# A change to a kernel

A Trainium2 kernel in raw Bass. Each change is traced through the code before it is run; then its result is given, and at the end why.

## The inputs

From the reference program:

~~~python
kernel_name = 'mk_xattn_ffn_d2_seqx_r4_5eabf1'
~~~

The reference program's inputs, by name, type and shape:

~~~text
x: float32 [16, 256, 256]
ctx_1024: float32 [16, 256, 256]
mask_1x1xSxS2_if1: int32 [1, 1, 256, 256]
L0_xattn_Wq: float32 [256, 256]
L0_xattn_bq: float32 [256]
L0_xattn_Wk: float32 [256, 256]
L0_xattn_bk: float32 [256]
L0_xattn_Wv: float32 [256, 256]
L0_xattn_bv: float32 [256]
L0_xattn_Wo: float32 [256, 256]
L0_xattn_bo: float32 [256]
L0_ffn_router_w: float32 [256, 16]
L0_ffn_router_b: float32 [16]
L0_ffn_gate_up_proj: float32 [16, 256, 512]
L0_ffn_gate_up_bias: float32 [16, 512]
L0_ffn_down_proj: float32 [16, 256, 256]
L0_ffn_down_bias: float32 [16, 256]
L1_xattn_Wq: float32 [256, 256]
L1_xattn_bq: float32 [256]
L1_xattn_Wk: float32 [256, 256]
L1_xattn_bk: float32 [256]
L1_xattn_Wv: float32 [256, 256]
L1_xattn_bv: float32 [256]
L1_xattn_Wo: float32 [256, 256]
L1_xattn_bo: float32 [256]
L1_ffn_w_gate: int32 [768, 256]
L1_ffn_w_up: int32 [768, 256]
L1_ffn_w_down: int32 [256, 768]
~~~

## The kernel

This version passes the check below. Parts that the changes do not touch are left out, as marked.

~~~python
from contextlib import ExitStack
import numpy as np
import concourse.bass as bass
from concourse import mybir
ALU = mybir.AluOpType
ACT = mybir.ActivationFunctionType
F32 = mybir.dt.float32
F32R = mybir.dt.float32r
F16 = mybir.dt.float16
BF16 = mybir.dt.bfloat16
I32 = mybir.dt.int32
U32 = mybir.dt.uint32
AX_X = mybir.AxisListType.X
P = 128
D = 256
KC = D // P
TOKENS = 4096
H = 16
E = 16
DH = D // H
UNIT = 256
UNITS = TOKENS // UNIT
QT = UNIT // P
# ... lines 24 to 36 left out
def attention(nc, tag, x_in, x_out, ctx_t, w, masks, query_rows, key_rows):
    with ExitStack() as ctx:
        def sb(name, shape, dt=F32):
            return ctx.enter_context(nc.sbuf_tensor(f"{tag}_{name}", shape, dt))
# ... lines 41 to 48 left out
        ps_s = ctx.enter_context(nc.psum_tensor(f"{tag}_ps_s", [P, 2, QT, UNIT], F32))
        ps_t = ctx.enter_context(nc.psum_tensor(f"{tag}_ps_t", [P, 2, QT, UNIT], F32))
        ps_o = ctx.enter_context(nc.psum_tensor(f"{tag}_ps_o", [P, 2, 2, UNIT], F32))
        ps_a = ctx.enter_context(nc.psum_tensor(f"{tag}_ps_a", [P, 2, UNIT], F32))
# ... lines 53 to 57 left out
        wo = sb("wo", [P, 2, 4, D], F32R)
# ... lines 59 to 64 left out
        if masks:
            mraw = sb("mraw", [P, 2, QT, UNIT], I32)
            mbias = sb("mbias", [P, 2, QT, UNIT], BF16)
        half = sb("half", [P, QT])
        xin = sb("xin", [P, 2, QT, D])
        xbo = sb("xbo", [P, 2, QT, D])
# ... lines 71 to 75 left out
        v1 = sb("v1", [P, 2, QT, H, 32])
        stats = sb("stats", [P, QT, 6])
        mv = sb("mv", [P, QT, 2])
        rstd = sb("rstd", [P, QT])
        xn = sb("xn", [P, QT, D])
# ... lines 81 to 83 left out
        mx = sb("mx", [P, QT, H])
        mt = sb("mt", [H, 2, UNIT], F16)
        pt = sb("pt", [P, 8, QT, span])
        rec = sb("rec", [P, UNIT])
        recs = sb("recs", [P, UNIT])
        an = sb("an", [P, 2, UNIT])
        ahi = sb("ahi", [P, 4, UNIT], F32R)
        alo = sb("alo", [P, 4, UNIT], F32R)
        yout = sb("yout", [P, 2, QT, D])
# ... lines 93 to 102 left out
        weights = [(w[name], dst, w_raw[:, 2 * n:2 * n + (4 if name == "wo" else 2)], scale if name == "wq" else 1.0)
                   for n, (name, dst) in enumerate((("wq", wq), ("wk", wk), ("wv", wv), ("wo", wo)))]
        def load_unit(sp, u, b):
            for q, view in enumerate(x_in(u)):
                sp.dma_start(xin[:, b, q], view).then_inc(x_loaded[b], 16)
            sp.dma_start(cin[:, b], ctx_t(u)).then_inc(ctx_loaded[b], 16)
        with nc.Block() as block:
            @block.sync
            def _(sp):
                for n, (src, dst, raw, by) in enumerate(weights):
# ... lines 113 to 127 left out
            def _(act):
                for n, (src, dst, raw, by) in enumerate(weights):
# ... lines 130 to 142 left out
            def _(dve):
                nc.vector.memset(ks[:], 0.0).then_inc(ks_set, 1)
                for n, (src, dst, raw, by) in enumerate(weights):
# ... lines 146 to 152 left out
        c1 = CREDIT
        stats_done = sem("stats_done"); mv_done = sem("mv_done"); rs1 = sem("rs1"); rstd_done = sem("rstd_done")
        xn_done = sem("xn_done"); xt_done = sem("xt_done"); xhi_done = sem("xhi_done"); xlo_done = sem("xlo_done")
        chi_done = sem("chi_done"); clo_done = sem("clo_done"); xbo_done = sem("xbo_done")
# ... lines 157 to 160 left out
        ml_done = sem("ml_done"); m_stacked = sem("m_stacked")
        st_done = sem("st_done"); exp_done = sem("exp_done"); pv_done = sem("pv_done")
        rec_done = sem("rec_done"); recs_done = sem("recs_done"); an_done = sem("an_done")
        ahi_done = sem("ahi_done"); alo_done = sem("alo_done"); alo3_done = sem("alo3_done"); wo_done = sem("wo_done"); y_done = sem("y_done")
        stored = [sem("stored0"), sem("stored1")]
        counters = {
            "act": [xhi_done, qh_done, kh_done, mh_done, exp_done, ahi_done],
            "dve": [stats_done, mv_done, xlo_done, ql_done, kl_done, v1_done, max_done, ml_done,
                    rec_done, recs_done, an_done, alo3_done, y_done],
# ... lines 170 to 183 stand in the diff
        with nc.Block() as block:
            @block.sync
            def _(sp):
                def load(u, b):
                    sp.wait_ge(xn_done, c1 + 2 * (u - 1))
                    sp.wait_ge(xbo_done, c1 + u - 1)
                    sp.sem_inc(apart, 1)
# ... lines 191 to 197 stand in the diff
                            sp.sem_inc(apart, 1)
                        for n in (0, 2, 1):
                            sp.wait_ge(ql_done if n == 1 else qh_done, c1 + u + 3)
                            sp.dma_start(qs[32 * n:32 * n + 32, b].rearrange("d (j m) t -> d j (m t)", m=2),
                                         nat[:, n % 2].rearrange("p m t -> p (m t)")).then_inc(qs_stacked, 16)
                        for n in (0, 1, 2):
# ... lines 204 to 208 left out
                                             ).then_inc(ks_stacked, 16)
                    if s:
                        for i, done in ((0, mh_done), (1, ml_done)):
                            sp.wait_ge(done, c1 + u + 2)
                            row = rows_s + 2 * i
                            sp.dma_start(qs[row:row + 2, 1 - b], mt[:, i, :]).then_inc(m_stacked, 16)
# ... lines 215 to 241 stand in the diff
                    if not p:
                        for g in range(3 if t else 0):
                            part_low(g)
                        return
                    n = u + 2
# ... lines 247 to 249 left out
                    nc.gpsimd.tensor_scalar(rstd[:], mv[:, :, 1], EPS, None, ALU.add).then_inc(rs1, 1)
# ... lines 251 to 255 left out
                    for q in range(QT):
# ... lines 257 to 267 left out
                    pool.wait_ge(y_done, c1 + n - 1)
                    for q in range(QT):
                        last = nc.gpsimd.tensor_tensor(xbo[:, b, q], xin[:, b, q], bo[:], ALU.add)
                    last.then_inc(xbo_done, 1)
                run_units(pool, step)
# ... lines 273 to 279 stand in the diff
                        nc.scalar.activation(pt[:, h % 8], ps_t[:, h % 2, :, 0:span], ACT.Exp).then_inc(exp_done, 1)
                    def part_high(g):
                        act.wait_ge(an_done, c1 + 4 * u + g + 1)
                        act.wait_ge(wo_done, c1 + u)
                        nc.scalar.copy(ahi[:, g], an[:, g % 2]).then_inc(ahi_done, 1)
                    def project_high(part, done, ps, bias, high_done):
# ... lines 286 to 289 left out
                        for m in range(2):
                            last = nc.scalar.activation(nat[:, part, m], ps[:, m], ACT.Identity, bias=bias[:, m:m + 1])
                        last.then_inc(high_done, 1)
                    for step_h in range(H + LAG):
                        if t and step_h < H:
                            exps(step_h)
                        if p and step_h == 8:
                            act.wait_ge(xt_done, c1 + u + 3)
                            act.wait_ge(q_done, c1 + u + 2)
                            nc.scalar.copy(xhi[:], ps_a[:]).then_inc(xhi_done, 1)
                        if p and step_h == 12:
                            project_high(0, q_done, ps_a, bq, qh_done)
                        if p and step_h == 14:
                            project_high(2, k_done, ps_b, bk, kh_done)
                        if t and step_h in (7, 11, 15):
                            part_high((step_h - 7) // 4)
                    if s:
                        act.wait_ge(mtr_done, c1 + u + 2)
                        if t:
                            act.wait_ge(m_stacked, 32 * (u + 1))
                        nc.scalar.activation(mt[:, 0, :], ps_a[0:H, 0, :], ACT.Copy, scale=1.0 / MSTEP).then_inc(mh_done, 1)
                    if t:
                        part_high(3)
                run_units(act, step)
# ... lines 314 to 329 stand in the diff
                            dve.wait_ge(alo_done, c1 + 3 * u)
                            dve.wait_ge(alo3_done, c1 + u)
                        else:
                            dve.wait_ge(alo_done, c1 + 3 * u + g - 1)
                        nc.vector.tensor_tensor(an[:, g % 2], ps_o[:, g % 2, g // 2], recs[:], ALU.mult).then_inc(an_done, 1)
                    def project_low(part, hi_done, ps, bias, stacked, lo_done):
# ... lines 336 to 338 left out
                        for m in range(2):
                            last = nc.vector.scalar_tensor_tensor(nat[:, part, m], ps[:, m], bias[:, m:m + 1],
                                                                  nat[:, part - 1, m], ALU.add, ALU.subtract)
                        last.then_inc(lo_done, 1)
                    for step_h in range(H + LAG):
                        h = step_h - LAG
# ... lines 345 to 349 left out
                        if p and step_h == 1:
                            dve.wait_ge(x_loaded[b], (n - b) * 16 + 32)
                            for q in range(QT):
                                nc.vector.bn_stats(stats[:, q], xin[:, b, q]).then_inc(stats_done, 1)
                            for q in range(QT):
# ... lines 355 to 358 left out
                        if p and step_h == 10:
                            dve.wait_ge(xhi_done, c1 + n + 1)
                            dve.wait_ge(q_done, c1 + n)
                            nc.vector.tensor_tensor(xlo[:], ps_a[:], xhi[:].bitcast(F32), ALU.subtract).then_inc(xlo_done, 1)
                        if p and step_h == 13:
# ... lines 364 to 371 stand in the diff
                            dve.wait_ge(m_stacked, 32 * (u + 1))
# ... lines 373 to 379 stand in the diff
                        dve.wait_ge(v_done, c1 + n + 1)
                        if t:
                            dve.wait_ge(pv_done, c1 + 4 * u + 4)
                        for q in range(QT):
                            last = nc.vector.tensor_tensor(v1[:, b, q, :, 0:DH],
# ... lines 385 to 399 stand in the diff
                start(pe, counters["pe"])
                def three(out, pairs):
                    ops = [(x, y) for ah, al, bh, bl in pairs for x, y in ((ah, bh), (ah, bl), (al, bh))]
# ... lines 403 to 409 stand in the diff
                        pe.wait_ge(an_done, c1 + 4 * u + g - 1)
                        for kt in range(QT):
                            for j in range(4):
                                h = 4 * g + j
                                out = ps_o[32 * j:32 * j + 32, g % 2, g // 2]
# ... lines 415 to 417 left out
                                else:
                                    last = nc.tensor.matmul(out, v1[:, b, kt, h], pt[:, h % 8, kt],
                                                            start=kt == 0, stop=kt == QT - 1, tile_position=(0, 32 * j))
                        last.then_inc(pv_done, 1)
                    for step_h in range(H + LAG):
                        if t and step_h < H:
                            h = step_h
# ... lines 425 to 428 left out
                            for k in range(QT):
                                if masks:
                                    nc.tensor.matmul(ps_t[:, h % 2, k], ident16[:], mbias[:, 1, k], start=True, stop=False)
                                seen = slice(k * P, k * P + P) if kinds else slice(0, UNIT)
# ... lines 433 to 439 left out
                        if s and step_h >= LAG:
                            h = step_h - LAG
# ... lines 442 to 445 left out
                            pe.wait_ge(max_done, c1 + 16 * (u + 1) + h - 1)
                            for q in range(QT):
                                if masks:
                                    nc.tensor.matmul(ps_s[:, h % 2, q], ident16[:], mbias[:, 0, q], start=True, stop=False)
                                seen = slice(q * P, q * P + P) if kinds else slice(0, UNIT)
# ... lines 451 to 456 stand in the diff
                            pe.wait_ge(xn_done, c1 + 2 * n + 2)
                            pe.wait_ge(y_done, c1 + u)
                            pe.wait_ge(ml_done, c1 + u + 1)
                            for q in range(QT):
                                for c in range(KC):
                                    last = nc.tensor.transpose(ps_a[:, c, q * P:q * P + P], xn[:, q, c * P:c * P + P], ident[:])
                            last.then_inc(xt_done, 1)
                        if p and step_h == 11:
                            pe.wait_ge(xlo_done, c1 + n + 1)
                            for m in range(2):
                                cols = slice(m * P, m * P + P)
                                last = three(ps_a[:, m], [(wq[:, 0, c, cols], wq[:, 1, c, cols], xhi[:, c], xlo[:, c]) for c in range(KC)])
                            last.then_inc(q_done, 1)
                        if p and step_h == 13:
                            pe.wait_ge(clo_done, c1 + n + 1)
                            pe.wait_ge(v1_done, c1 + n)
                            for m in range(2):
                                cols = slice(m * P, m * P + P)
                                last = three(ps_b[:, m], [(wk[:, 0, c, cols], wk[:, 1, c, cols], chi[:, b, c], clo[:, b, c]) for c in range(KC)])
                            last.then_inc(k_done, 1)
                    if s:
                        pe.wait_ge(max_done, c1 + 16 * (u + 1) + 16)
                        pe.wait_ge(ql_done, c1 + n + 1 if p else c1 + n)
                        pe.wait_ge(y_done, c1 + u)
                        for q in range(QT):
                            last = nc.tensor.transpose(ps_a[0:H, 0, q * P:q * P + P], mx[:, q, :], ident[:])
                        last.then_inc(mtr_done, 1)
                    if p:
                        pe.wait_ge(kl_done, c1 + n + 1)
                        for q in range(QT):
# ... lines 487 to 503 stand in the diff
    T = TOKENS // P
    C = 4
    CH = T // C
    K = 4
    R = SLOT_ROWS
# ... lines 509 to 512 left out
    with ExitStack() as ctx:
        def sb(name, shape, dt=F32):
            return ctx.enter_context(nc.sbuf_tensor(f"ex_{name}", shape, dt))
        def sem(name):
            return ctx.enter_context(nc.semaphore(f"ex_{name}"))
# ... lines 518 to 527 left out
        with ExitStack() as rctx:
            def rt(name, shape, dt=F32):
                return rctx.enter_context(nc.sbuf_tensor(f"rt_{name}", shape, dt))
            def rsem(name):
                return rctx.enter_context(nc.semaphore(f"rt_{name}"))
# ... lines 533 to 554 left out
            def chunks(eng, step):
                with eng.Fori(0, CH // 2 - 1) as r:
# ... lines 557 to 560 left out
            with nc.Block() as block:
# ... lines 562 to 576 left out
                    def step(u, r, b, more):
                        if more:
                            sp.wait_ge(xn_done, u * C + C)
                            load(u + 2, b)
                        for n in range(2 if more or b == 0 else 0):
                            sp.wait_ge(w_lo, u * 4 + 2 * n + 2)
                            sp.sem_inc(apart, 1)
                            load_weights(u * 2 + n + 2, n)
                        sp.wait_ge(hi_done, u + 1)
                        sp.sem_inc(apart, 1)
                        sp.wait_ge(lo_done, CREDIT + u + 1)
                        sp.sem_inc(apart, 1)
                        sp.dma_start(rows_dram[bass.ds(u * C * P, C * P), :].rearrange("(q p) d -> p q d", p=P),
                                     xh[:, b].rearrange("p q a d -> p q (a d)")).then_inc(h_stored[b], 16)
# ... lines 591 to 594 left out
                def _(pool):
# ... lines 596 to 611 left out
                    def step(u, r, b, more):
                        pool.wait_ge(mv_done, u * C + C)
                        pool.sem_inc(apart, 1)
                        nc.gpsimd.tensor_scalar(rstd[:], mv[:, :, 1], EPS, None, ALU.add).then_inc(var_done, 1)
                        pool.wait_ge(var_done, u + 1)
                        nc.gpsimd.tensor_tensor(rstd[:], rstd[:], half[:], ALU.pow).then_inc(rstd_done, 1)
                        pool.wait_ge(hi_done, u + 1)
                        nc.gpsimd.tensor_tensor(xh[:, b, :, 1], xn[:, b], xh[:, b, :, 0], ALU.subtract).then_inc(lo_done, 1)
# ... lines 620 to 622 left out
                def _(dve):
# ... lines 624 to 627 left out
                    nc.vector.tensor_scalar(g_bias[:, :, 2:4], g_bias[:, :, 2:4], WS, None, ALU.add)
                    dve.sem_inc(lg_added, CREDIT)
                    def choose(u, b):
                        dve.wait_ge(lg_done, CREDIT + u + 1)
                        nc.vector.tensor_tensor(logits[:], ps_l[:, b, 0:C * E].rearrange("p (q e) -> p q e", e=E),
                                                rb[:].unsqueeze(1).to_broadcast([P, C, E]), ALU.add).then_inc(lg_added, 1)
# ... lines 634 to 669 left out
                    with dve.Fori(1, CH // 2) as r:
# ... lines 671 to 675 left out
                    def step(u, r, b, more):
                        for n in range(2):
                            e = u * 2 + n
                            act.wait_ge(w_loaded[n], u * 32 + 32)
                            nc.scalar.activation(gu_hi[:, bass.ds(e, 1)].rearrange("p o c n -> p (o c) n"), raw[:, n, 0:KC], ACT.Copy, scale=WS).then_inc(w_hi, 1)
                            nc.scalar.activation(dn_hi[:, bass.ds(e, 1)].rearrange("p o c n -> p (o c) n"), raw[:, n, KC].rearrange("p (c n) -> p c n", c=KC), ACT.Copy, scale=WS).then_inc(w_hi, 1)
                        act.wait_ge(xn_done, u * C + C)
                        act.wait_ge(h_stored[b], r * 16 + 16)
                        nc.scalar.copy(xh[:, b, :, 0], xn[:, b]).then_inc(hi_done, 1)
                        act.wait_ge(xt_done, CREDIT + u + 1)
                        nc.scalar.copy(xt[:], ps_x[:]).then_inc(xt_copied, 1)
# ... lines 687 to 693 left out
                    def step(u, r, b, more):
                        pe.wait_ge(xn_done, u * C + C)
                        for q in range(C):
                            for c in range(KC):
                                last = nc.tensor.transpose(ps_x[:, c, q * P:q * P + P], xn[:, b, q, c * P:c * P + P], ident[:])
                        last.then_inc(xt_done, 1)
                        pe.wait_ge(xt_copied, u + 1)
                        pe.wait_ge(lg_added, CREDIT + u - 1)
                        for q in range(C):
                            for c in range(KC):
                                last = nc.tensor.matmul(ps_l[:, b, q * E:q * E + E], xt[:, c, q * P:q * P + P], rw[:, c], start=c == 0, stop=c == KC - 1)
                        last.then_inc(lg_done, 1)
# ... lines 706 to 720 left out
            with nc.Block() as block:
                @block.vector
                def _(dve):
# ... lines 724 to 736 left out
                    then(nc.vector.reciprocal(total[:], total[:]))
# ... lines 738 to 743 left out
                    then(nc.vector.tensor_tensor_scan(upto[:].rearrange("p e t -> p (e t)"), carry[:].rearrange("p e t -> p (e t)"),
                                                      prod[:, 0:T // K].rearrange("p a k e -> p (a k e)"), 0.0, ALU.mult, ALU.add))
# ... lines 746 to 748 left out
                    then(nc.vector.tensor_tensor_scan(end[:], one_e[:], tiles[:], 0.0, ALU.mult, ALU.add))
# ... lines 750 to 752 left out
                    then(nc.vector.tensor_tensor(rank[:], rank[:], ps_r[:, 1].rearrange("p (t e) -> p t e", e=E), ALU.add))
                    then(nc.vector.tensor_tensor(rank[:], rank[:], first[:].unsqueeze(1).to_broadcast([P, T, E]), ALU.add))
# ... lines 755 to 776 left out
                    then(nc.vector.tensor_scalar(tokenf[:], ps_t[:, 0:NH], float(TOKENS // 2), None, ALU.add))
# ... lines 778 to 804 left out
        with ExitStack() as cctx:
            def cb(name, shape, dt=F32):
                return cctx.enter_context(nc.sbuf_tensor(f"cp_{name}", shape, dt))
            def csem(name):
                return cctx.enter_context(nc.semaphore(f"cp_{name}"))
# ... lines 810 to 817 left out
            yout = cb("yout", [P, 2, 2, D])
            idx_set = csem("idx_set"); xt_done = csem("xt_done"); xt_copied = csem("xt_copied"); gu_done = csem("gu_done")
            gate_done = csem("gate_done"); up_done = csem("up_done"); upg_done = csem("upg_done"); sg_done = csem("sg_done")
            act_done = csem("act_done"); ahi_done = csem("ahi_done"); alo_done = csem("alo_done")
            y_done = csem("y_done"); y_copied = csem("y_copied")
            gathered = [csem("gathered0"), csem("gathered1")]; stored = [csem("stored0"), csem("stored1")]
            def run(eng, counts, step):
                for s in counts:
                    eng.sem_inc(s, CREDIT)
                for i in range(-3, 2):
                    step(i, i % 2)
                with eng.Fori(1, TILES // 2 - 2) as r:
# ... lines 830 to 833 left out
            def live(i, ahead):
                return not isinstance(i, int) or 0 <= i + ahead < TILES
# ... lines 836 to 845 left out
            with nc.Block() as block:
                @block.sync
                def _(sp):
                    def step(i, b):
                        if live(i, -2):
                            sp.wait_ge(y_copied, at(i - 2))
                            sp.sem_inc(apart, 1)
                            sp.dma_start(y_dram[bass.ds((i - 2) * R, R), :].rearrange("(q p) d -> p q d", p=P), yout[:, b]).then_inc(stored[b], 16)
                    for s in stored:
                        sp.sem_inc(s, PAIR_CREDIT)
                    run(sp, [], step)
                    for b in range(2):
                        sp.wait_ge(stored[b], at_store(TILES - 2 + b, b))
                @block.gpsimd
                def _(pool):
                    def step(i, b):
                        if live(i, 3):
                            n = 1 - b
                            pool.wait_ge(idx_set, at(i + 3))
                            pool.wait_ge(xt_done, at(i + 1))
                            pool.sem_inc(apart, 1)
                            for h in range(2):
                                nc.gpsimd.indirect_dma_start(rows[:, n, h], None, rows_dram[:, :],
                                                             bass.IndirectOffsetOnAxis(ap=slot_token[:, n, h:h + 1], axis=0)).then_inc(gathered[n], 16)
                        if live(i, 0):
                            pool.wait_ge(ahi_done, at(i))
                            pool.wait_ge(y_done, at(i - 2))
                            nc.gpsimd.tensor_tensor(a_lo[:, b], act_f[:, b], a_hi[:, b], ALU.subtract).then_inc(alo_done, 1)
                    run(pool, [alo_done], step)
                @block.vector
                def _(dve):
                    def step(i, b):
                        if live(i, 3):
                            n = 1 - b
                            if live(i, 1):
                                dve.wait_ge(gathered[n], at_gather(i + 1, n))
                            nc.vector.tensor_copy(slot_token[:, n], token[:, bass.ds(i * 2 + 6, 2)]).then_inc(idx_set, 1)
                        if live(i, 0):
                            e = expert_of(i, mybir.EngineType.DVE)
                            dve.wait_ge(gu_done, at(i))
                            for m in range(2):
                                nc.vector.tensor_scalar(gate[:, b, m], ps_g[:, b, m], g_bias[:, bass.ds(e, 1), m], LIMIT * WS, ALU.add, ALU.min).then_inc(gate_done, 1)
                            for m in range(2):
                                nc.vector.tensor_scalar(up[:, b, m], ps_g[:, b, 2 + m], g_bias[:, bass.ds(e, 1), 2 + m], (1 - LIMIT) * WS, ALU.add, ALU.max).then_inc(up_done, 1)
                            dve.wait_ge(up_done, at(i, 2))
                            nc.vector.scalar_tensor_tensor(up[:, b], up[:, b], (1 + LIMIT) * WS, gate[:, b], ALU.min, ALU.mult).then_inc(upg_done, 1)
                            dve.wait_ge(upg_done, at(i))
                            dve.wait_ge(sg_done, at(i))
                            dve.wait_ge(alo_done, at(i - 2))
                            nc.vector.scalar_tensor_tensor(act_f[:, b], up[:, b], 1.0 / (WS * WS), sg[:, b], ALU.mult, ALU.mult).then_inc(act_done, 1)
                    run(dve, [idx_set, gate_done, up_done, upg_done, act_done], step)
                @block.scalar
                def _(act):
                    def step(i, b):
                        if live(i, 1):
                            act.wait_ge(xt_done, at(i + 1))
                            act.wait_ge(gu_done, at(i - 1))
                            nc.scalar.copy(xt[:, 1 - b], ps_x[:, 1 - b]).then_inc(xt_copied, 1)
                        if live(i, 0):
                            act.wait_ge(gate_done, at(i, 2))
                            act.wait_ge(act_done, at(i - 2))
                            nc.scalar.activation(sg[:, b], gate[:, b], ACT.Sigmoid, scale=ALPHA / WS).then_inc(sg_done, 1)
                            act.wait_ge(act_done, at(i))
                            act.wait_ge(y_done, at(i - 2))
                            nc.scalar.copy(a_hi[:, b], act_f[:, b]).then_inc(ahi_done, 1)
                        if live(i, -2):
                            act.wait_ge(y_done, at(i - 2))
                            act.wait_ge(stored[b], at_store(i - 4, b))
                            nc.scalar.activation(yout[:, b], ps_y[:, b], ACT.Copy, scale=1.0 / WS).then_inc(y_copied, 1)
                    run(act, [xt_copied, sg_done, ahi_done, y_copied], step)
                @block.tensor
                def _(pe):
                    def step(i, b):
                        if live(i, 1):
# ... lines 920 to 922 left out
                            for part in range(2):
                                for c in range(KC):
                                    for h in range(2):
                                        last = nc.tensor.transpose(ps_x[:, n, part, c, h * P:h * P + P], rows[:, n, h, part * D + c * P:part * D + c * P + P], ident16[:])
                            last.then_inc(xt_done, 1)
                        if live(i, 0):
# ... lines 929 to 933 left out
                            for m in range(4):
                                ops = [(wt, part, c) for c in range(KC) for wt, part in ((gu_hi, 0), (gu_hi, 1), (gu_lo, 0))]
                                for n, (wt, part, c) in enumerate(ops):
                                    last = nc.tensor.matmul(ps_g[:, b, m], wt[:, bass.ds(e, 1), c, m * P:m * P + P].rearrange("p o n -> p (o n)"),
                                                            xt[:, b, part, c], start=n == 0, stop=n == len(ops) - 1)
                            last.then_inc(gu_done, 1)
                        if live(i, -2):
                            e = expert_of(i - 2, mybir.EngineType.PE)
                            pe.wait_ge(alo_done, at(i - 2))
                            pe.wait_ge(y_copied, at(i - 4))
                            for h in range(2):
                                ops = [(a, wt, c) for c in range(KC) for a, wt in ((a_hi, dn_hi), (a_hi, dn_lo), (a_lo, dn_hi))]
                                for n, (a, wt, c) in enumerate(ops):
                                    last = nc.tensor.matmul(ps_y[:, b, h], a[:, b, c, h * P:h * P + P], wt[:, bass.ds(e, 1), c].rearrange("p o n -> p (o n)"),
                                                            start=n == 0, stop=n == len(ops) - 1)
                            last.then_inc(y_done, 1)
                    run(pe, [xt_done, gu_done, y_done], step)
        with ExitStack() as mctx:
            def mb(name, shape, dt=F32):
                return mctx.enter_context(nc.sbuf_tensor(f"cb_{name}", shape, dt))
            def msem(name):
                return mctx.enter_context(nc.semaphore(f"cb_{name}"))
# ... lines 956 to 960 left out
            stored = [msem("stored0"), msem("stored1")]
            slot_set = msem("slot_set"); sc_set = msem("sc_set"); sct_done = msem("sct_done"); sct_copied = msem("sct_copied"); bias_done = msem("bias_done"); added = msem("added")
            def tiles_of(eng, counts, step):
                for s in counts:
                    eng.sem_inc(s, CREDIT)
                step(0, 0, True)
                step(1, 1, True)
                with eng.Fori(1, T // 2) as r:
                    for b in range(2):
                        step(r * 2 + b, b, False)
            with nc.Block() as block:
                @block.sync
                def _(sp):
                    def load(t, b):
                        sp.dma_start(xin[:, b], x_in[bass.ds(t * P, P), :]).then_inc(x_loaded[b], 16)
                    def store(t, b):
                        sp.wait_ge(added, t * 5 + (CREDIT + 5))
                        sp.sem_inc(apart, 1)
                        sp.dma_start(x_out[bass.ds(t * P, P), :], acc[:, b]).then_inc(stored[b], 16)
                    for b in range(2):
                        load(b, b)
                    with sp.Fori(0, T // 2 - 1) as r:
# ... lines 983 to 987 left out
                    for b in range(2):
                        sp.wait_ge(stored[b], 8 * T)
                @block.gpsimd
                def _(pool):
                    def step(t, b, fresh):
                        pool.wait_ge(slot_set, t + (CREDIT + 1))
                        pool.wait_ge(added, t * 5 + (CREDIT - 5))
                        pool.sem_inc(apart, 1)
                        for k in range(K):
                            nc.gpsimd.indirect_dma_start(picked[:, b, k], None, y_dram[:, :],
                                                         bass.IndirectOffsetOnAxis(ap=slot[:, b, k:k + 1], axis=0)).then_inc(picked_done[b], 16)
                    tiles_of(pool, [], step)
                @block.vector
                def _(dve):
                    def set_slots(t, b):
                        nc.vector.tensor_copy(slot[:, b], pos[:, bass.ds(t, 1)].rearrange("p o k -> p (o k)")).then_inc(slot_set, 1)
                    def step(t, b, last):
                        dve.wait_ge(x_loaded[b], (t - b) * 8 + 16)
                        dve.wait_ge(bias_done, t + (CREDIT + 1))
                        if not (isinstance(t, int) and t < 2):
                            dve.wait_ge(stored[b], (t - b) * 8)
                        nc.vector.tensor_tensor(acc[:, b], xin[:, b], ps_d[:, b, 0:D], ALU.add).then_inc(added, 1)
                        dve.wait_ge(picked_done[b], (t - b) * 32 + 64)
                        for k in range(K):
                            dve.wait_ge(added, t * 5 + (CREDIT + 1 + k))
                            nc.vector.scalar_tensor_tensor(acc[:, b], picked[:, b, k], wts[:, bass.ds(t, 1), k], acc[:, b], ALU.mult, ALU.add).then_inc(added, 1)
                        if not last:
                            set_slots(t + 2, b)
# ... lines 1016 to 1021 left out
                    with dve.Fori(1, T // 2 - 1) as r:
# ... lines 1023 to 1028 left out
                    def step(t, b, fresh):
                        act.wait_ge(sct_done, t + (CREDIT - 1))
                        nc.scalar.copy(sc[:, b], scores[:, bass.ds(t, 1)].rearrange("p o e -> p (o e)")).then_inc(sc_set, 1)
                        act.wait_ge(sct_done, t + (CREDIT + 1))
                        act.wait_ge(bias_done, t + (CREDIT - 1))
                        nc.scalar.copy(sct[:, b], ps_s[0:E, b, 0:P]).then_inc(sct_copied, 1)
# ... lines 1035 to 1037 left out
                    def step(t, b, fresh):
                        pe.wait_ge(sc_set, t + (CREDIT + 1))
                        pe.wait_ge(sct_copied, t + (CREDIT - 1))
                        nc.tensor.transpose(ps_s[0:E, b, 0:P], sc[:, b], ident[:]).then_inc(sct_done, 1)
                        pe.wait_ge(sct_copied, t + (CREDIT + 1))
                        pe.wait_ge(added, t * 5 + (CREDIT - 5))
                        nc.tensor.matmul(ps_d[:, b, 0:D], sct[:, b], d_bias[:], start=True, stop=True).then_inc(bias_done, 1)
                    tiles_of(pe, [sct_done, bias_done], step)
def gated_ffn(nc, x_in, x_out, w):
    U = 512
    UN = TOKENS // U
    QT = U // P
    HC = 768 // P
    S = float(np.float32(1.0 / 127.0))
    with ExitStack() as ctx:
        def sb(name, shape, dt=F32):
            return ctx.enter_context(nc.sbuf_tensor(f"ff_{name}", shape, dt))
        def sem(name):
            return ctx.enter_context(nc.semaphore(f"ff_{name}"))
# ... lines 1057 to 1064 left out
        ident = sb("ident", [P, P]); half = sb("half", [P, QT])
        xin = sb("xin", [P, 2, QT, D])
        xres = sb("xres", [P, 2, QT, D])
        stats = sb("stats", [P, QT, 6]); mv = sb("mv", [P, QT, 2]); rstd = sb("rstd", [P, QT])
        xn = sb("xn", [P, QT, D])
# ... lines 1070 to 1072 left out
        yout = sb("yout", [P, 2, QT, D])
# ... lines 1074 to 1079 left out
        with nc.Block() as block:
# ... lines 1081 to 1093 left out
            def _(act):
                for n, (hi, lo) in enumerate(parts):
# ... lines 1096 to 1105 left out
            def _(dve):
                for n, (hi, lo) in enumerate(parts):
# ... lines 1108 to 1113 left out
        c1 = CREDIT
# ... lines 1115 to 1118 left out
        hlo_done = sem("hlo_done"); y_done = sem("y_done"); out_done = sem("out_done")
        stored = [sem("stored0"), sem("stored1")]
        counters = {
# ... lines 1122 to 1124 left out
            "pe": [xt_done, gu_done, y_done],
        }
        def start(eng, sems):
            for s in sems:
                eng.sem_inc(s, CREDIT)
        def run_units(eng, step):
            step(-1, 1, True, False, False)
            step(0, 0, True, True, False)
            with eng.Fori(0, UN // 2 - 1) as r:
                step(r * 2 + 1, 1, True, True, True)
                step(r * 2 + 2, 0, True, True, True)
            step(UN - 1, 1, False, True, True)
            step(UN, 0, False, False, True)
        with nc.Block() as block:
            @block.sync
            def _(sp):
                def step(u, b, more, here, d):
                    if more:
                        sp.wait_ge(xn_done, c1 + 4 * (u + 1))
                        sp.dma_start(xin[:, b], x_in(u + 2)).then_inc(x_loaded[b], 16)
                    if here:
                        sp.wait_ge(out_done, c1 + 4 * (u - 1))
                        sp.dma_start(xres[:, b], x_in(u)).then_inc(res_loaded[b], 16)
                    if d:
                        sp.wait_ge(out_done, c1 + 4 * u)
                        sp.dma_start(x_out(u - 1), yout[:, 1 - b]).then_inc(stored[1 - b], 16)
                for b in range(2):
                    sp.sem_inc(stored[b], 16)
# ... lines 1153 to 1160 left out
                for b in range(2):
                    sp.wait_ge(stored[b], 16 + 16 * (UN // 2))
            @block.gpsimd
            def _(pool):
                start(pool, counters["pool"])
                def step(u, b, n, g, d):
                    def low(j):
                        pool.wait_ge(hhi_done, c1 + 6 * u + j + 1)
                        nc.gpsimd.tensor_tensor(hlo[:, b, j], hf[:, j % 2], hhi[:, b, j].bitcast(F32), ALU.subtract).then_inc(hlo_done, 1)
                    for j in range(HC):
                        if g:
                            low(j)
                        if n and j == 0:
                            pool.wait_ge(mv_done, c1 + 4 * (u + 1) + 4)
                            pool.wait_ge(xn_done, c1 + 4 * (u + 1))
                            pool.sem_inc(apart, 1)
                            nc.gpsimd.tensor_scalar(rstd[:], mv[:, :, 1], EPS, None, ALU.add).then_inc(rs1, 1)
                            pool.wait_ge(rs1, c1 + u + 2)
                            nc.gpsimd.tensor_tensor(rstd[:], rstd[:], half[:], ALU.pow).then_inc(rstd_done, 1)
                run_units(pool, step)
            @block.scalar
            def _(act):
                start(act, counters["act"])
                def step(u, b, n, g, d):
# ... lines 1185 to 1188 left out
                    def high(j):
                        act.wait_ge(hf_done, c1 + 6 * u + j + 1)
                        if j == 0:
                            act.wait_ge(y_done, c1 + 4 * (u - 1))
# ... lines 1193 to 1207 left out
            def _(dve):
                start(dve, counters["dve"])
                def step(u, b, n, g, d):
                    m = u + 1
                    for j in range(HC):
# ... lines 1213 to 1235 left out
                        if d and j >= 2:
                            t = j - 2
                            dve.wait_ge(y_done, c1 + 4 * (u - 1) + t + 1)
                            if t == 0:
                                dve.wait_ge(res_loaded[1 - b], (u - 1 - (1 - b)) * 8 + 16)
                                if isinstance(u, int):
                                    if (u - 1) // 2 > 0:
                                        dve.wait_ge(stored[1 - b], 16 + 16 * ((u - 1) // 2))
                                else:
                                    dve.wait_ge(stored[1 - b], 16 + (u - 1 - (1 - b)) * 8)
                            nc.vector.scalar_tensor_tensor(yout[:, 1 - b, t], ps_y[:, t % 2, 0:D], S * S, xres[:, 1 - b, t],
                                                           ALU.mult, ALU.add).then_inc(out_done, 1)
                run_units(dve, step)
            @block.tensor
            def _(pe):
                start(pe, counters["pe"])
                def step(u, b, n, g, d):
                    for j in range(HC):
# ... lines 1254 to 1263 left out
                        if d and 1 <= j <= 4:
# ... lines 1265 to 1267 left out
                            toks = slice((j - 1) * P, j * P)
# ... lines 1269 to 1272 left out
                            last.then_inc(y_done, 1)
# ... lines 1274 to 1312 left out
def layout(i):
# ... lines 1314 to 1326 left out
    for layer in ("L0", "L1"):
# ... lines 1328 to 1331 left out
        wo = np.zeros((H, 2, DH, D), np.float32)
# ... lines 1333 to 1357 left out
~~~

## The check

Each version is built for the chip and then run in the instruction-level simulator with its race detector on. The run must end, and the outputs must be finite and agree with the reference within bounds. A version can fail by a data race, a semaphore race, a deadlock, NaN or inf, wrong values, a read of memory that it has not written, or a refusal by the build. The simulator fills memory that was never written with NaN and refuses most reads of bytes that still belong to an earlier tile.

## Change 1, to the kernel above

~~~diff
--- before.py
+++ after.py
@@ -170,14 +170,16 @@
             "pool": [rs1, rstd_done, xn_done, chi_done, clo_done, xbo_done, alo_done],
             "pe": [xt_done, q_done, k_done, v_done, s_done, mtr_done, st_done, pv_done, wo_done],
         }
-        def run_units(eng, step):
-            step(-2, 0, False, False, True)
-            step(-1, 1, False, True, True)
-            with eng.Fori(0, UNITS // 2 - 1) as r:
-                step(r * 2, 0, True, True, True)
-                step(r * 2 + 1, 1, True, True, True)
-            step(UNITS - 2, 0, True, True, False)
-            step(UNITS - 1, 1, True, False, False)
+        def run_units(eng, step, ahead=2):
+            def peeled(u):
+                step(u, u % 2, 0 <= u < UNITS, 0 <= u + 1 < UNITS, u + 2 < UNITS, 0 <= u - 1)
+            for u in range(-2, 2):
+                peeled(u)
+            with eng.Fori(1, (UNITS - ahead) // 2) as r:
+                for b in range(2):
+                    step(r * 2 + b, b, True, True, True, True)
+            for u in range(UNITS - ahead, UNITS + 1):
+                peeled(u)
         def start(eng, sems):
             for s in sems:
                 eng.sem_inc(s, CREDIT)
@@ -191,7 +193,11 @@
                     sp.wait_ge(clo_done, c1 + u - 1)
                     sp.sem_inc(apart, 1)
                     load_unit(sp, u, b)
-                def step(u, b, t, s, p):
+                def step(u, b, t, s, p, o):
+                    if o:
+                        sp.wait_ge(y_done, c1 + u)
+                        for q, view in enumerate(x_out(u - 1)):
+                            sp.dma_start(view, yout[:, 1 - b, q]).then_inc(stored[1 - b], 16)
                     if p:
                         if t:
                             sp.wait_ge(st_done, c1 + 16 * u + 16)
@@ -215,27 +221,15 @@
                     if p:
                         if not isinstance(u, int) or u + 4 < UNITS:
                             load(u + 4, b)
-                    if t:
-                        sp.wait_ge(y_done, c1 + u + 1)
-                        for q, view in enumerate(x_out(u)):
-                            sp.dma_start(view, yout[:, b, q]).then_inc(stored[b], 16)
                 for b in range(2):
                     sp.sem_inc(stored[b], 16)
-                step(-2, 0, False, False, True)
-                step(-1, 1, False, True, True)
-                with sp.Fori(0, UNITS // 2 - 2) as r:
-                    step(r * 2, 0, True, True, True)
-                    step(r * 2 + 1, 1, True, True, True)
-                step(UNITS - 4, 0, True, True, True)
-                step(UNITS - 3, 1, True, True, True)
-                step(UNITS - 2, 0, True, True, False)
-                step(UNITS - 1, 1, True, False, False)
+                run_units(sp, step, 4)
                 for b in range(2):
                     sp.wait_ge(stored[b], 16 + 32 * (UNITS // 2))
             @block.gpsimd
             def _(pool):
                 start(pool, counters["pool"])
-                def step(u, b, t, s, p):
+                def step(u, b, t, s, p, o):
                     def part_low(g):
                         pool.wait_ge(ahi_done, c1 + 4 * u + g + 1)
                         nc.gpsimd.tensor_tensor(alo[:, g], an[:, g % 2], ahi[:, g].bitcast(F32), ALU.subtract).then_inc(alo_done, 1)
@@ -273,7 +267,7 @@
             @block.scalar
             def _(act):
                 start(act, counters["act"])
-                def step(u, b, t, s, p):
+                def step(u, b, t, s, p, o):
                     def exps(h):
                         act.wait_ge(st_done, c1 + 16 * u + h + 1)
                         act.wait_ge(pv_done, c1 + 4 * u + h // 4 - 1)
@@ -314,16 +308,19 @@
             @block.vector
             def _(dve):
                 start(dve, counters["dve"])
-                def step(u, b, t, s, p):
+                def step(u, b, t, s, p, o):
                     n = u + 2
-                    def normalise(g):
+                    def invert(g, part):
                         dve.wait_ge(pv_done, c1 + 4 * u + g + 1)
                         dve.wait_ge(recs_done, c1 + 4 * u + g)
-                        nc.vector.reciprocal(rec[:], ps_o[:, g % 2, g // 2]).then_inc(rec_done, 1)
-                        dve.wait_ge(rec_done, c1 + 4 * u + g + 1)
+                        cols = slice(part * P, part * P + P)
+                        nc.vector.reciprocal(rec[:, cols], ps_o[:, g % 2, g // 2, cols]).then_inc(rec_done, 1)
+                    def spread(g):
+                        dve.wait_ge(rec_done, c1 + 8 * u + 2 * g + 2)
                         dve.wait_ge(an_done, c1 + 4 * u + g)
                         dve.sem_inc(apart, 1)
                         nc.vector.stream_shuffle(recs[:], rec[:], [16 + i % 16 for i in range(32)]).then_inc(recs_done, 1)
+                    def weigh(g):
                         dve.wait_ge(recs_done, c1 + 4 * u + g + 1)
                         dve.wait_ge(ahi_done, c1 + 4 * u + g - 1)
                         if g < 2:
@@ -364,8 +361,21 @@
                             project_low(1, qh_done, ps_a, bq, qs_stacked, ql_done)
                         if p and step_h == 15:
                             project_low(3, kh_done, ps_b, bk, ks_stacked, kl_done)
-                        if t and step_h in (6, 10, 14):
-                            normalise((step_h - 6) // 4)
+                        if t and step_h >= 6:
+                            g = (step_h - 6) // 4
+                            if step_h % 4 == 2:
+                                invert(g, 0)
+                            elif step_h % 4 == 3:
+                                invert(g, 1)
+                            elif step_h % 4 == 0:
+                                spread(g)
+                            else:
+                                weigh(g)
+                        if o and step_h == 3:
+                            dve.wait_ge(wo_done, c1 + u)
+                            dve.wait_ge(xbo_done, c1 + u)
+                            dve.wait_ge(stored[1 - b], (u - 2 + b) * 16 + 16)
+                            nc.vector.tensor_tensor(yout[:, 1 - b], ps_a[:], xbo[:, 1 - b], ALU.add).then_inc(y_done, 1)
                     if s:
                         dve.wait_ge(mh_done, c1 + u + 2)
                         if t:
@@ -373,7 +383,10 @@
                         nc.vector.scalar_tensor_tensor(mt[:, 1, :], ps_a[0:H, 0, :], 1.0 / MSTEP, mt[:, 0, :],
                                                        ALU.mult, ALU.subtract).then_inc(ml_done, 1)
                     if t:
-                        normalise(3)
+                        invert(3, 0)
+                        invert(3, 1)
+                        spread(3)
+                        weigh(3)
                         dve.wait_ge(ahi_done, c1 + 4 * u + 4)
                         nc.vector.tensor_tensor(alo[:, 3], an[:, 1], ahi[:, 3].bitcast(F32), ALU.subtract).then_inc(alo3_done, 1)
                     if p:
@@ -385,15 +398,6 @@
                                                            ps_b[:, q].rearrange("p (h d) -> p h d", d=DH),
                                                            bv[:].rearrange("p (h d) -> p h d", d=DH), ALU.add)
                         last.then_inc(v1_done, 1)
-                    if t:
-                        dve.wait_ge(wo_done, c1 + u + 1)
-                        dve.wait_ge(xbo_done, c1 + u + 1)
-                        if isinstance(u, int):
-                            if u >= 2:
-                                dve.wait_ge(stored[b], 16 + 32 * (u // 2))
-                        else:
-                            dve.wait_ge(stored[b], 16 + (u - b) * 16)
-                        nc.vector.tensor_tensor(yout[:, b], ps_a[:], xbo[:, b], ALU.add).then_inc(y_done, 1)
                 run_units(dve, step)
             @block.tensor
             def _(pe):
@@ -403,7 +407,7 @@
                     for i, (x, y) in enumerate(ops):
                         last = nc.tensor.matmul(out, x, y, start=i == 0, stop=i == len(ops) - 1)
                     return last
-                def step(u, b, t, s, p):
+                def step(u, b, t, s, p, o):
                     n = u + 2
                     def values(g):
                         pe.wait_ge(exp_done, c1 + 16 * u + 4 * g + 4)
@@ -451,6 +455,17 @@
                                 last = nc.tensor.matmul(ps_s[:, h % 2, q, 0:span], qs[0:rows_s, 1 - b, h // 2, q * P:q * P + P],
                                                         ks[0:rows_s, 1 - b, key_head, seen], start=not masks, stop=True)
                             last.then_inc(s_done, 1)
+                        if o and step_h == 2:
+                            pe.wait_ge(ml_done, c1 + u + 1 if t else c1 + u)
+                            pe.wait_ge(alo_done, c1 + 3 * u)
+                            for q in range(QT):
+                                toks = slice(q * P, q * P + P)
+                                for g in range(4):
+                                    if g == 3 and q == 0:
+                                        pe.wait_ge(alo3_done, c1 + u)
+                                    for i, (x, y) in enumerate(((ahi, 0), (ahi, 1), (alo, 0))):
+                                        last = nc.tensor.matmul(ps_a[:, q], x[:, g, toks], wo[:, y, g], start=g + i == 0, stop=g + i == 5)
+                            last.then_inc(wo_done, 1)
                         if t and step_h == H + LAG - 1:
                             values(3)
                         if p and step_h == 7:
@@ -487,17 +502,6 @@
                             toks = slice(q * P, q * P + P)
                             last = three(ps_b[:, q], [(chi[:, b, c, toks], clo[:, b, c, toks], wv[:, 0, c], wv[:, 1, c]) for c in range(KC)])
                         last.then_inc(v_done, 1)
-                    if t:
-                        pe.wait_ge(ml_done, c1 + u + 2 if s else c1 + u + 1)
-                        pe.wait_ge(alo_done, c1 + 3 * u + 3)
-                        for q in range(QT):
-                            toks = slice(q * P, q * P + P)
-                            for g in range(4):
-                                if g == 3 and q == 0:
-                                    pe.wait_ge(alo3_done, c1 + u + 1)
-                                for i, (x, y) in enumerate(((ahi, 0), (ahi, 1), (alo, 0))):
-                                    last = nc.tensor.matmul(ps_a[:, q], x[:, g, toks], wo[:, y, g], start=g + i == 0, stop=g + i == 5)
-                        last.then_inc(wo_done, 1)
                 run_units(pe, step)
         clear(nc, sems)
 def routed_experts(nc, x_in, x_out, w):
~~~

### Trace

1. Hunks in order.
 - `run_units`: peeled units -2..1, `Fori(1, (UNITS - ahead) // 2)`, peeled tail through unit 16; new flag `o`.
 - SP: the store of `yout` moves to the front of the next step (`o`, `x_out(u - 1)`, `stored[1 - b]`); the loop becomes `run_units(sp, step, 4)`.
 - Pool and ACT: signature only.
 - DVE: `normalise` becomes `invert` (two halves of `rec`, `rec_done` twice), `spread` (`recs`) and `weigh` (`an`), spread over step_h 6 to 17. The `yout` add moves to step_h 3 of the next step.
 - DVE tail: the four calls for g = 3; the old `yout` block goes, with its `wo_done`, `xbo_done` and `stored` waits.
 - PE: the `wo` product into `ps_a` moves to step_h 2 of the next step.

2. Trips. Engines with ahead=2 run u = -2, -1, 0, 1, then r = 1..6 giving 2..13, then 14, 15, 16. SP with ahead=4 runs -2..1, r = 1..5 giving 2..11, then 12..16. At u = 16 only `o` is true; at u = 1 `o` is first true; at u = 0, `t`, `s` and `p` are all true. `load(u + 4, b)` last runs at u = 11 (unit 15), and the integer test stops it from 12 on. The trips cover every unit once.

3. Is the `stored` count right? For v = u-1 in buffer 1-b, earlier stores on that buffer number v//2, each worth 32, over a credit of 16. At u = 1, b = 1: (1-2+1)*16+16 = 16, the credit. At u = 4, b = 0: v = 3, one earlier unit, and 2*16+16 = 48 = 16+32. At u = 16, b = 0: 14*16+16 = 240 = 16+32*7. The final wait is 16+32*8 = 272. The counts agree.

4. `ps_a` is [2, 256] fp32, exactly one 2 KiB bank. The moved product waits `ml_done, c1 + u + 1 if t else c1 + u`. `ml_done` rises in steps -1..14, so at the start of step u ≤ 15 it reaches c1+u+1, and at u = 16 it stands at c1+16 = c1+u. The following `xt` transposes and `mtr` transposes wait `y_done, c1 + u`, which is y(u-1), made at step_h 3 of this step.
 At u = 16 no `y_done` wait stands before the product. However, `alo_done >= c1+48` requires `an` of unit 15, which DVE issues after the y(14) add of step 15. The Trainium skill's VectorE page says that a next op does not start until the pipe empties, with an early start for ops not held. The read of `ps_a` is thus at least many waits earlier on that queue, since `weigh(0)` sits behind semaphores produced by other engines. No failure is established here.

5. `ahi` and `alo` reuse: ACT waits `wo_done, c1 + u` before writing `ahi[:, g]`, and that is wo(u-1), now issued at PE step_h 2 of step u. Pool's `alo` waits for `ahi_done`, so it is behind it as well. `alo3_done, c1 + u` guards g = 3 for both operands. These close.

6. Does moving y create a cycle through Pool? In step u, Pool waits `y_done, c1 + n - 1` = c1+u+1, y(u), now made by DVE in step u+1 at step_h 3. Before that DVE needs x of unit u+3, loaded by SP in step u-1, and early scores of unit u+2, stacked by SP in step u before its `load(u + 4, b)`. Nothing printed there needs Pool beyond its `xbo` of step u. SP's own `y_done, c1 + u` at the front of step u needs DVE only up to step_h 3. No cycle shows.

7. `rec_done` now rises 8 per unit: `c1 + 8 * u + 2 * g + 2` is both halves of g. `invert` waits `recs_done, c1 + 4 * u + g`, so the previous shuffle has finished reading `rec`. `weigh` waits for `recs_done` and for the two readers of its `an` slot. The bank of `ps_o` is g % 2, and PE's `an_done, c1 + 4 * u + g - 1` protects it. The counts close.

8. Step range: with `step_h >= 6`, g = (step_h-6)//4. Parts for g = 0 fall at 6, 7, 8, 9; g = 1 at 10, 11, 12, 13; g = 2 at 14, 15, 16, 17. This needs H + LAG = 18. The value of `LAG` is left out.

9. The new positions change where `an_done` is reached. Who waits for it, and does DVE wait on them first? ACT runs `part_high` at step_h 7, 11, 15, with `act.wait_ge(an_done, c1 + 4 * u + g + 1)`.
 - g = 0: ACT stops at step_h 7, after exps(7). DVE reaches `weigh(0)` at step_h 9. PE's steps 8 and 9 appear to need only exps already issued, though their exact wait lines are left out. DVE's wait on `xhi_done`, which ACT makes at step_h 8, comes at DVE step_h 10, after `weigh(0)`. No cycle.
 - g = 1: ACT stops at step_h 11 for `an_done >= c1 + 4u + 2`. `weigh(1)` is at DVE step_h 13. In that same trip the earlier branch is `if p and step_h == 13:` with `project_low(1, qh_done, ps_a, bq, qs_stacked, ql_done)`, which stands before the `if t and step_h >= 6` block.

10. What does `project_low(1, qh_done, ...)` need? Its body reads `nat[:, part - 1, m]`, that is `nat[:, 0]`, written by ACT in `project_high(0, q_done, ps_a, bq, qh_done)`. Its wait lines are left out, but `hi_done` is a parameter not used in the printed lines, so it can only be used in the left-out part, as the wait that orders this read. `qh_done` is incremented only by that ACT call, at ACT step_h 12, after `part_high(1)` at step_h 11.

11. Numbers for u = 0, the first step with `t` and `p`. ACT has finished step_h 10, runs exps(11), then waits `an_done >= c1+2`. `an_done` stands at c1+1 after `weigh(0)`. DVE at step_h 13 waits for `qh_done` of unit 2; ACT has issued it for units 0 and 1 only (u = -2, -1). ACT's next increment lies behind its `an_done` wait, and DVE's next `an_done` increment lies behind its `qh_done` wait. Both queues are in order, so neither can pass. The cycle is independent of timing.

12. Before the change, `normalise(1)` ran whole at step_h 10, so `an_done` reached c1+2 before DVE met `qh_done` at 13. The split moved its last part past that wait. For g = 2 there is no such cycle: DVE's `kh_done` wait at step_h 15 is met by ACT step_h 14, which precedes `part_high(2)` at 15, and `weigh(2)` at 17 then follows.

13. Weighing: the y and `wo` moves hold in the printed lines; `LAG` remains unseen. The certain fault is the ACT/DVE cycle at u = 0, step_h 13, on every schedule, before any output store. Units -2 and -1 skip the `t` branch and pass through. The remaining reservation is that the wait inside `project_low` is inferred from its parameter and its read of `nat`. The forecast is a deadlock.

Verdict before the run: it deadlocks (chance of passing: 3 in 100).

### Result

The version deadlocked.

~~~text
DeadlockException: Deadlock detected!
simulate(): machine quiescent with 42 timeline(s) still parked — deadlock:
  core 0 I-1448: parked on SemWait { wait: SyncWait { sync_type: semaphore, id: 128, ant_name: Some("l0_qh_done"), wait_mode: sem_ge_imm, wait_value: Some(19), wait_reg: None }, receive_overhead_ns: 11 }
  core 0 I-179: parked on SemWait { wait: SyncWait { sync_type: semaphore, id: 141, ant_name: Some("l0_st_done"), wait_mode: sem_ge_imm, wait_value: Some(32), wait_reg: None }, receive_overhead_ns: 0 }
  core 0 I-2637: parked on SemWait { wait: SyncWait { sync_type: semaphore, id: 142, ant_name: Some("l0_exp_done"), wait_mode: sem_ge_imm, wait_value: Some(29), wait_reg: None }, receive_overhead_ns: 29 }
~~~

## Trying a fix

Step 11 found it: `l0_qh_done` at 19 is credit 16 plus units -2, -1 and 0, so it asks for unit 2's increment. Repair: run `weigh(1)` before `project_low(1, ...)`. Delaying that call to step_h 14 keeps the split. `st_done` 32 and `exp_done` 29 are dependent waits.

~~~diff
--- before.py
+++ after.py
@@ -358,5 +358,5 @@
                             dve.wait_ge(q_done, c1 + n)
                             nc.vector.tensor_tensor(xlo[:], ps_a[:], xhi[:].bitcast(F32), ALU.subtract).then_inc(xlo_done, 1)
-                        if p and step_h == 13:
+                        if p and step_h == 14:
                             project_low(1, qh_done, ps_a, bq, qs_stacked, ql_done)
                         if p and step_h == 15:
~~~

With `weigh(1)` at 13, ACT passes `part_high(1)`, issues exps(12) and `project_high(0, ...)`, and DVE meets `qh_done` at 14. `kh_done` at 15 comes before `part_high(2)`, and `ql_done` is wanted only by SP's stacking and PE's tail. No count or space changes. The risks are the unseen `LAG`, which must be 2, Pool's left-out order, and a fault in the moved output add that the early deadlock hid. Chance of passing: 84 in 100.

The patched version passed the check.

The run confirms the cure in the simulator; nothing ran on a chip. Only the low query projection moves, one trip later; the split stays. Placing that call after the `weigh` block in trip 13 should serve too (not run). "units -2, -1 and 0" are steps, which bring units 0, 1 and 2. That `ql_done` has no other waiter is read from the printed lines alone; the left-out lines may hold another.

## Why change 1 failed

The deciding rule is that the ScalarE and VectorE queues are strict FIFO, stated by the Trainium skill's TensorE page: an increment behind a stuck wait cannot be issued. Before the change, `normalise(1)` ran whole at step_h 10, and that order alone put the second `an_done` of the unit ahead of VectorE's `qh_done` wait. A chip would hang too (not run).

The trace in hindsight. The forecast was right. Steps 9 to 11 decided it, and they hold. Step 10 inferred the wait inside `project_low` from a left-out body; the message names `qh_done` without naming the engine, and the pass after delaying that one call bears the inference out.

Step 9 rested on left-out PE lines for g = 0; the parked `exp_done` shows ScalarE went past step_h 7. Step 8 left `LAG` open, and step 4 left the `ps_a` ordering at u = 16 without a full proof; the patched version keeps both sets of lines and passes the simulator, which settles nothing about the chip.

To carry over. When one engine's block is split over later trips of a loop, compare the new trip of each semaphore increment with the waits now ahead of it on that queue, and check that the engine consuming it does not wait for it before issuing what those waits need.
